# A change to a kernel

A Trainium2 kernel in Tile. Each change is traced through the code before it is run; then its result is given, and at the end why.

## The inputs

From the reference program:

~~~python
kernel_name = 'mk_xattn_seq_d2_seqx_r2_b4c051'
~~~

The reference program's inputs, by name, type and shape:

~~~text
x: float32 [4, 1024, 512]
ctx_1024: float32 [4, 64, 512]
L0_xattn_Wq_s: float32 [16, 512, 32]
L0_xattn_bq_s: float32 [16, 32]
L0_xattn_Wk_s: float32 [16, 512, 32]
L0_xattn_bk_s: float32 [16, 32]
L0_xattn_Wv_s: float32 [16, 512, 32]
L0_xattn_bv_s: float32 [16, 32]
L0_xattn_W1: float32 [512, 512]
L0_xattn_b1: float32 [512]
L0_xattn_g1: float32 [512]
L0_xattn_be1: float32 [512]
L0_xattn_Wq_c: float32 [16, 512, 32]
L0_xattn_bq_c: float32 [16, 32]
L0_xattn_Wk_c: float32 [16, 512, 32]
L0_xattn_bk_c: float32 [16, 32]
L0_xattn_Wv_c: float32 [16, 512, 32]
L0_xattn_bv_c: float32 [16, 32]
L0_xattn_W2: float32 [512, 512]
L0_xattn_b2: float32 [512]
L0_xattn_g2: float32 [512]
L0_xattn_be2: float32 [512]
L0_xattn_g3: float32 [512]
L0_xattn_be3: float32 [512]
L0_xattn_Wf1: float32 [512, 2048]
L0_xattn_bf1: float32 [2048]
L0_xattn_Wf2: float32 [2048, 512]
L0_xattn_bf2: float32 [512]
L1_xattn_Wt: float32 [512, 512]
L1_xattn_bt: float32 [512]
L1_xattn_Wv: float32 [512, 512]
L1_xattn_bv: float32 [512]
L1_xattn_Wg: float32 [512, 1024]
L1_xattn_bg: float32 [512]
L1_xattn_gamma: float32 [512]
L1_xattn_beta: float32 [512]
~~~

## The kernel

This version passes the check below. Parts that the changes do not touch are left out, as marked.

~~~python
import math
from contextlib import ExitStack
import concourse.bass as bass
import concourse.tile as tile
from concourse import mybir
from concourse._compat import with_exitstack
from concourse.masks import make_identity
F32 = mybir.dt.float32
FR = mybir.dt.float32r
AF = mybir.ActivationFunctionType
ALU = mybir.AluOpType
AX = mybir.AxisListType
PSUM = bass.MemoryType.PSUM
DRAM = bass.MemoryType.DRAM
P = 128
B, T, C, H = 4, 1024, 512, 16
# ... lines 17 to 19 left out
NC = C // P
NF = FF // P
TG = 512
NJ = TG // P
NG = T // TG
NT = T // P
# ... lines 26 to 31 left out
Z = {'eb0': ['st', 's', 'st'], 'eb1': ['s', 'st'], 'tn': 0, 'alf': 30, 'spf': 2, 'vo': 0, 'ring': 5, 'rq': 'scalar', 'pf': 30, 'gt': 0, 'ge': ['vector', 'scalar', 'gpsimd'], 'gw': 1, 'chain': [(0, 0), (0, 1)], 'wst': 1, 'p4f': 0.75, 'sp0': 1, 'a0': 1.5, 'dv1': [1, 3, 5, 7], 'sn': 0, 'stay2': 4, 'jm': 2, 'banks': ['tp', 'tp', 'mm', 'mm'], 'tail': 'g0 S g1 D t4 t5 g2 t6 t7 g3 g4 g5 g6 g7', 'za': [0, 0, 0, 0, 0, 0, 0, 1], 'ba': [0, 0, 0, 0, 0, 1, 1, 1], 'hp': 500, 'grp': 2, 'grp0': 0, 'lag': 1, 's': 4, 'f': 0, 'st': 3, 'av': 1, 'tpm': 's', 'den': 'st', 'main': 1.0, 'ahead0': 1.5, 'ahead1': 1.5, 'phi0': 10, 'phi1': 10, 'dv': [], 'mp': 2, 'ahead_l': 1.5, 'spread': 1, 'amg': 1, 'amt': 1, 'sa1': 1, 'w2l': 0, 'a2k': 16, 'a2': 5, 'a2s': 4, 'xp': 12, 'late': [0.38, 0.25, 0.12, 0.25], 'tpl': 6, 'fill': 1.0, 'so0': 10, 'so1': 20, 'so2': 0, 'den_at': 0, 'o3': [0, 3, 1, 2], 'o9': [0, 7, 1, 6, 2, 5, 4, 3], 'o5': [0, 5, 1, 4, 2, 3], 'o7': [0, 7, 2, 1, 3, 6, 4, 5], 'val': {(0, 1): (1, 0), (1, 1): (0, 1), (2, 0): (1, 1)}, 'lat': [0.2, 1.0, 0], 'pt': 7, 'per': 1, 'den_add': 'p', 'dve': 1}
# ... lines 33 to 36 left out
def raw(ap):
    return ap.bitcast(F32)
@with_exitstack
def decoder_then_fusion(ctx: ExitStack, tc: tile.TileContext, x, ctxT, cols, rows,
# ... lines 41 to 45 left out
    dram = ctx.enter_context(tc.tile_pool(name="dram", bufs=1, space=DRAM))
    def chunks(w):
        return w.rearrange("(c p) n -> p c n", p=P)
    def load_row(pool, name, eng=None):
        i = ROWS.index(name)
        t = pool.tile([P, C], F32, tag=f"row_{name}", name=f"row_{name}")
        (eng or nc.scalar).dma_start(t, rows[i : i + 1, :].to_broadcast([P, C]))
        return t
    def split(hi, lo, src, uid, lo_eng=None):
        latest["hi"] = nc.scalar.copy(hi, src).ins
        (lo_eng or nc.vector).tensor_tensor(lo, src, hi, ALU.subtract)
    def split_biased(hi, lo, src, bias):
        nc.scalar.activation(hi, src, AF.Identity, bias=bias)
        nc.vector.scalar_tensor_tensor(lo, src, bias, hi, ALU.add, ALU.subtract)
    def products(ps, a, b, n_terms, a_at, b_at, begun=False):
        last = n_terms - 1
        for c in range(n_terms):
            for k, (i, j) in enumerate(((0, 0), (0, 1), (1, 0))):
                nc.tensor.matmul(ps, a_at(a[i], c), b_at(b[j], c), start=not begun and c == 0 and k == 0,
                                 stop=c == last and k == 2)
    def product_steps(psum_of, a, b, a_at, b_at, width, end, bias=None):
        held = {}
# ... lines 68 to 71 left out
                    nc.tensor.matmul(held["ps"], *bias(), start=True, stop=False)
            for k, (i, j) in enumerate(((0, 0), (0, 1), (1, 0))):
                nc.tensor.matmul(held["ps"], a_at(a()[i], c), b_at(b()[j], c),
                                 start=not bias and c == 0 and k == 0, stop=c == NC - 1 and k == 2)
# ... lines 76 to 83 left out
        speed = [v for v, s in zip(speed or [1.0] * len(streams), streams) if s]
        sooner = [v for v, s in zip(sooner or [0] * len(streams), streams) if s]
        streams = [s for s in streams if s]
        left = [sum(t for t, _ in s) or 1 for s in streams]
        total, at = list(left), [0] * len(streams)
# ... lines 89 to 99 left out
    def behind(*engines):
        stack = ExitStack()
        for eng in engines:
            last = next(i for i in reversed(nc.cur_bb.bb.instructions) if i.engine == eng.engine)
            stack.enter_context(tc.issue_after(last))
        return stack
    ident = const.tile([P, P], F32, tag="ident", name="ident")
# ... lines 107 to 117 left out
    def col(name, c):
        at = COL_AT[name] + c
        return colv[:, at : at + 1]
# ... lines 121 to 126 left out
        rstd = small.tile([P, 1], F32, tag="rstd", name=f"rstd_{uid}")
        nc.gpsimd.tensor_scalar(rstd, mv[:, 1:2], 1.0, EPS, ALU.mult, ALU.add)
        latest["rstd"] = nc.gpsimd.tensor_tensor(rstd, rstd, neg_half, ALU.pow).ins
        return mv[:, 0:1], rstd
    def normalise(dst, src, uid):
        mean, rstd = moments(src, uid)
        nc.vector.tensor_scalar(dst, src, mean, rstd, ALU.subtract, ALU.mult)
    groups = [(b, n) for b in range(B) for n in range(NG)]
    def dram_tiles(name, keys, shape):
        return {k: dram.tile(shape, F32, tag=f"{name}_{'_'.join(map(str, k))}",
                             name=f"{name}_{'_'.join(map(str, k))}") for k in keys}
# ... lines 138 to 144 left out
    x2_dram = dram_tiles("x2", tiles_all, [P, C])
    x3_dram = dram_tiles("x3", tiles_all, [P, C])
    wm_dram = dram.tile([P, 2, NC, C], F32, tag="wm_d", name="wm_d")
    side_dram = dram.tile([3, B, C], F32, tag="side_d", name="side_d")
# ... lines 149 to 153 left out
        src = part.rearrange("p c (b s) -> p c b s", s=S)
# ... lines 155 to 158 left out
        src = t.rearrange("p (n r d) -> p n r d", r=2, d=DH)
# ... lines 160 to 171 left out
    def invert_steps(b, n, eng=nc.scalar):
        flat = "h (a t) -> (h a) t"
        held = {}
        def load():
            held["dens"] = small.tile([P, H * TG // P], F32, tag="dens", name=f"dens_x{b}_{n}", bufs=2)
            eng.dma_start(held["dens"], den_dram[b, n].rearrange(flat, t=H * TG // P))
# ... lines 178 to 187 left out
            def load():
                held["low"] = pool.tile([P, C], FR, tag="chunk", name=f"{name}_l_{c}", bufs=slots)
                nc.scalar.dma_start(raw(held["low"]), chunks(w)[:, c, :])
# ... lines 191 to 202 left out
        parts = [pool.tile([P, NC, C], FR, tag=f"{name}{k}", name=f"{name}{k}") for k in range(2)]
# ... lines 204 to 226 left out
        side = every(chunks(WvT), wgv, wt)
# ... lines 228 to 230 left out
        held = {}
# ... lines 232 to 235 left out
        def halve(pool, name, tag, c):
            if c == 0:
                held[name] = [pool.tile([P, NC, C], FR, tag=f"{tag}{k}", name=f"{name}{k}") for k in range(2)]
            hi, lo = held[name]
            stream.take(lambda src: split(hi[:, c], lo[:, c], src, f"{name}_{c}"))
# ... lines 241 to 247 left out
            out_row = rows_pool.tile([P, C], F32, tag="side", name=f"side_{uid}", bufs=2)
# ... lines 249 to 262 left out
            def step(c):
                if c == 0:
                    held["ps"] = psum(f"psp_{uid}")[:m]
                stream.take(lambda w: nc.tensor.matmul(held["ps"], held[a][:, c, :], w, start=c == 0, stop=c == NC - 1))
                if c == NC - 1:
                    put(held["ps"], m, bias, dst, uid)
# ... lines 269 to 322 left out
            def turn():
                ps = psum("pvt")
                for o in range(NC):
                    nc.tensor.transpose(ps[:, o * B : (o + 1) * B], held["row_v"][:B, o * P : (o + 1) * P],
                                        ident[:B, :B])
                vpT = rows_pool.tile([P, NC, B], F32, tag="vpT", name="vpT")
                nc.vector.tensor_copy(vpT.rearrange("p c b -> p (c b)"), ps[:, : NC * B])
                held["vpT"] = vpT
# ... lines 331 to 342 left out
    def self_attention(ph):
# ... lines 344 to 352 left out
        ptp = ph.enter_context(tc.tile_pool(name="pt_a", reuse_waits="tile", bufs=Z["pt"]))
        ps_s = ph.enter_context(tc.tile_pool(name="ps_s", reuse_waits="tile", bufs=Z["s"], space=PSUM))
        ps_st = ph.enter_context(tc.tile_pool(name="ps_st", reuse_waits="tile", bufs=Z["st"], space=PSUM)) if Z["st"] else None
        ps_av = ph.enter_context(tc.tile_pool(name="ps_av", reuse_waits="tile", bufs=Z["av"], space=PSUM))
        ps_f = ph.enter_context(tc.tile_pool(name="ps_f", reuse_waits="tile", bufs=Z["f"], space=PSUM)) if Z["f"] else None
        ps_of = {"s": (ps_s, "s"), "st": (ps_st, "st") if ps_st else (ps_s, "s"), "f": (ps_f, "f"), "av": (ps_av, "av")}
        ring = ph.enter_context(tc.tile_pool(name="ring_a", reuse_waits="tile", bufs=1))
# ... lines 360 to 362 left out
        wp = fronts_of.enter_context(tc.tile_pool(name="w_a", reuse_waits="tile", bufs=4))
        xp = fronts_of.enter_context(tc.tile_pool(name="xp_a", reuse_waits="tile", bufs=4))
        xnp = fronts_of.enter_context(tc.tile_pool(name="xn_a", reuse_waits="tile", bufs=1))
# ... lines 366 to 379 left out
        ones = cst.tile([P, DH], F32, tag="ones", name="ones")
# ... lines 381 to 390 left out
        xn = {}
# ... lines 392 to 394 left out
            def load(j):
                i = n * NJ + j
                t = xp.tile([P, C], F32, tag="x", name=f"x_{b}_{i}")
                nc.sync.dma_start(t, x[b, i * P : (i + 1) * P, :])
                normalise(t, t, f"{uid}_{j}")
                hs.append(t)
# ... lines 401 to 425 left out
        slices = {}
# ... lines 427 to 445 left out
            def load():
                if n == 0:
                    ws["v"] = weight_slice("v", half, C // 2)
            def end(ps, j):
                v = outp.tile([P, C // 2], F32, tag="vout", name=f"vout_{b}_{n}_{half}_{j}")
                nc.scalar.copy(v, ps)
                nc.sync.dma_start(v_dram[b,][:, n * NJ + j, half * (C // 2) : (half + 1) * (C // 2)], v)
# ... lines 453 to 463 left out
                def load(which=which):
                    if n == 0:
                        ws[which, g] = weight_slice(which, g, P)
# ... lines 467 to 517 left out
            def begin():
                held["top"] = small.tile([P, HG, NJ, NG], F32, tag="top", name=f"top_{u}", bufs=2)
                held["least"] = small.tile([P, HG, NJ], F32, tag="least", name=f"least_{u}", bufs=2)
# ... lines 521 to 567 left out
                st = ps_of["st"][0].tile([P, m, w], F32, tag=ps_of["st"][1], name=f"st_{u}_{kb}_{r}")
# ... lines 569 to 629 left out
                def end():
                    dens = outp.tile([P, TG], F32, tag="dens", name=f"dens_{u}", bufs=1)
                    nc.scalar.copy(dens, den)
                    for n in range(NG):
                        if shared := columns(tiles, n):
                            nc.sync.dma_start(den_dram[b, n][g * HG : (g + 1) * HG, shared[1]],
                                              dens[::DH, shared[0]])
# ... lines 637 to 653 left out
        pieces = []
# ... lines 655 to 679 left out
        pieces[AHEAD] = pieces[2] + pieces[3] + loads(2, 0) + pieces[AHEAD][:k]
        early_banks[:] = ["s"]
        current = []
        def switch(name):
            def step():
                while current:
                    current.pop().__exit__(None, None, None)
                if name:
                    current.append(tc.tile_pool(name=name, bufs=1, reuse_waits="tile"))
                    step.pool = current[-1].__enter__()
            step.tile = lambda *a, **kw: step.pool.tile(*a, **kw)
            return step
        def late_steps():
            rows_pool = ph.enter_context(tc.tile_pool(name="rows_a", bufs=1, reuse_waits="tile"))
# ... lines 694 to 696 left out
            for name, part, wait in [parts[i] for i in ((0, 2, 1) if Z["vo"] else (0, 1, 2))]:
# ... lines 698 to 700 left out
                if Z["spread"]:
                    part = [(wait * 10000 / lead, f) for _, f in part[:lead]] + part[lead:]
                else:
                    part.insert(lead, (wait * 10000, lambda: None))
# ... lines 705 to 710 left out
        def in_turn(step):
            with behind(nc.scalar, nc.vector):
                step()
# ... lines 714 to 716 left out
        for i, pair in enumerate(split_steps(ring, Z["ring"])):
            apart(2 * NC + i, *pair)
        pieces[Z["pf"]].append((0, prefetch))
        for i, step in enumerate(clear_steps(mask[:, : HG * S])):
# ... lines 721 to 723 left out
        begun = []
# ... lines 725 to 751 left out
        first, others, end = tail()
# ... lines 753 to 757 left out
    def cross_attention(ph):
        def pool(name, bufs=1, **kw):
            return ph.enter_context(tc.tile_pool(name=f"{name}_x", bufs=bufs, reuse_waits="tile", **kw))
        w1p, rowp, hp, wqp, xnp, wts = pool("w1"), pool("row"), pool("hp", 4), pool("wq"), pool("xn"), pool("wts")
        sap, avp, xp = pool("sa", side="right"), pool("av", 2, side="right"), pool("xp", Z["xp"], side="right")
        ps_mm = ph.enter_context(tc.tile_pool(name="ps_mm_x", reuse_waits="tile", bufs=3, space=PSUM))
        ps_tp = ph.enter_context(tc.tile_pool(name="ps_tp_x", reuse_waits="tile", bufs=1, space=PSUM))
        ps_av = ph.enter_context(tc.tile_pool(name="ps_av_x", reuse_waits="tile", bufs=2, space=PSUM))
        ps_sc = ph.enter_context(tc.tile_pool(name="ps_sc_x", reuse_waits="tile", bufs=2, space=PSUM))
        def psum(name):
            return ps_mm.tile([P, TG], F32, tag="mm", name=name)
# ... lines 769 to 778 left out
        ptp = ph.enter_context(tc.tile_pool(name="pt_x", reuse_waits="tile", bufs=3))
        big = ph.enter_context(tc.tile_pool(name="big_x", reuse_waits="tile", bufs=1))
        def parts_of(name, uid, bufs=1):
# ... lines 782 to 785 left out
        def self_parts(b, n):
            uid = f"x{b}_{n}"
            def begin():
                if b == B - 1:
                    for step in invert_steps(b, n, nc.sync):
                        step()
                sas[b, n] = parts_of("qT", uid, 2) if Z["sa1"] and (b, n) == groups[1] else parts_of("sa", uid)
            def divide(g):
                inv = avp.tile([P, TG], F32, tag="inv", name=f"inv_{uid}_{g}")
                src = inv_dram[b, n].rearrange("(g r) t -> g r t", r=HG)
# ... lines 796 to 804 left out
        def self_end(b, n):
            uid = f"x{b}_{n}"
            xs, hs, held = [], [], {}
            def load(j):
                i = n * NJ + j
                t = xp.tile([P, C], F32, tag="x", name=f"x_{uid}_{j}")
                nc.sync.dma_start(t, x[b, i * P : (i + 1) * P, :])
                if (b, n) not in BY_ROWS:
                    nc.gpsimd.tensor_tensor(t, t, b1, ALU.add)
                xs.append(t)
# ... lines 815 to 820 left out
            def turn(c):
# ... lines 822 to 824 left out
                xn = held["xn"]
                tp = psum(f"tpn_{uid}_{c}")
# ... lines 827 to 833 left out
            loads = [(0, lambda j=j: load(j)) for j in range(NJ)]
# ... lines 835 to 840 left out
            turns = [(TG, lambda c=c: turn(c)) for c in range(NC)]
# ... lines 842 to 848 left out
        def cross(b, n):
            xs, qT = state[b, n]
# ... lines 851 to 853 left out
            def scores(j, half):
# ... lines 855 to 865 left out
                if half:
                    nc.vector.tensor_scalar(top, top, QSCALE, None, ALU.mult)
                    for h in range(HH):
                        nc.scalar.activation(pr[:, h], sc[:, h], AF.Exp, scale=-QSCALE,
                                             bias=top[:, h : h + 1], accum_out=den[:, h : h + 1])
# ... lines 871 to 878 left out
            def turn(j, half):
                uid = f"c{b}_{n * NJ + j}_{half}"
                pr = held.pop((j, half)).rearrange("p h s -> p (h s)")
                tp = ps_tp.tile([P, TG], F32, tag="tp", name=f"tpp_{uid}")
# ... lines 883 to 907 left out
            def project(j):
                return product_steps(lambda: ps_av.tile([P, C], F32, tag="av", name=f"po_c{b}_{n * NJ + j}"),
# ... lines 910 to 927 left out
        ends = [self_end(*at) for at in groups] + [([], [], [], [])] * 3
# ... lines 929 to 935 left out
        def load_context(b):
            eng = nc.sync if b else nc.scalar
# ... lines 938 to 940 left out
        gate = ExitStack()
        k = Z["a2k"]
        run(ends[1][1][:k])
        if Z["a2"] == 5:
# ... lines 945 to 948 left out
            if Z["gt"] == 1:
                gate = behind(*(getattr(nc, e) for e in Z["ge"]))
# ... lines 951 to 953 left out
        if Z["gt"] == 2:
            gate = behind(*(getattr(nc, e) for e in Z["ge"]))
        w2 = []
# ... lines 957 to 967 left out
                run(ends[2][0])
            run(ends[1][2])
        for k, at in enumerate(groups):
            later = list(ends[k + 1][3]) + ends[k + 2][2]
            for i, step in enumerate(ends[k + 3][0]):
                later.insert(2 * i, step)
            steps = cross(*at)
# ... lines 975 to 1136 stand in the diff
            cp = coupling[b]
# ... lines 1138 to 1154 stand in the diff
            nc.vector.tensor_scalar(rw, rw, inv, None, ALU.mult)
            rows_at["rw"] = rw
            for k, name in enumerate(("vision", "vgate")):
# ... lines 1158 to 1183 stand in the diff
            rw = rows_at["rw"][:, i : i + 1]
            nc.vector.scalar_tensor_tensor(gate, rows_at["vgate"], rw, gate, ALU.mult, ALU.add)
            nc.scalar.activation(gate, gate, AF.Sigmoid)
            nc.vector.scalar_tensor_tensor(gate, gate, rw, rows_at["vision"], ALU.mult, ALU.mult)
            nc.vector.tensor_tensor(gate, gate, z, ALU.add)
            mean, rstd = moments(gate, f"o{b}_{i}")
            if by == "P":
                shift = small.tile([P, 1], F32, tag="shift", name=f"shift_o{b}_{i}", bufs=2)
                nc.gpsimd.tensor_scalar(shift, mean, rstd, -1.0, ALU.mult, ALU.mult)
                nc.scalar.activation(g, gate, AF.Identity, bias=shift, scale=rstd)
                nc.gpsimd.tensor_tensor(g, g, rows_at["gamma"], ALU.mult)
                nc.gpsimd.tensor_tensor(g, g, rows_at["beta"], ALU.add)
            else:
                nc.vector.scalar_tensor_tensor(g, gate, mean, rows_at["gamma"], ALU.subtract, ALU.mult)
                if by == "M":
                    nc.scalar.activation(g, g, AF.Copy, scale=rstd)
                    nc.gpsimd.tensor_tensor(g, g, rows_at["beta"], ALU.add)
# ... lines 1201 to 1224 stand in the diff
                if item in "SD":
                    behind.close()
                    behind.enter_context(tc.issue_after(spread if item == "S" else summed))
# ... lines 1228 to 1249 stand in the diff
                nc.sync.dma_start(raw(rows_at["wm"][k]), wm_dram[:, k])
            rows_at["gamma"], rows_at["beta"] = load_row(t2, "gamma"), load_row(t2, "beta")
            rows_at["a0"] = t2.tile([P, B], F32, tag="a0", name="a0")
# ... lines 1253 to 1289 stand in the diff
_OUT = (B, T, C)
def kernel(**inputs):
    import numpy as np
    import concourse.bacc as bacc
    from concourse.bass_utils import run_bass_kernel_spmd as run
    a = {k: np.asarray(v) for k, v in inputs.items()}
    l0 = {k[len("L0_xattn_"):]: v for k, v in a.items() if k.startswith("L0_xattn_")}
# ... lines 1297 to 1314 left out
    args = [nc.dram_tensor(k, v.shape, mybir.dt.from_np(v.dtype), kind="ExternalInput").ap()
            for k, v in arrays.items()]
    args.append(nc.dram_tensor("out_0", _OUT, F32, kind="ExternalOutput").ap())
# ... lines 1318 to 1321 left out
~~~

## The check

Each version is built for the chip and then run in the instruction-level simulator with its race detector on. The run must end, and the outputs must be finite and agree with the reference within bounds. A version can fail by a data race, a semaphore race, a deadlock, NaN or inf, wrong values, a read of memory that it has not written, or a refusal by the build. The simulator fills memory that was never written with NaN and refuses most reads of bytes that still belong to an earlier tile. Tile gives a tile its slot at its first write; tiles of one tag take their slots in the order in which the code first writes them, while other ready work may be reordered; a deadlock over slots is found when the kernel is built.

## Change 1, to the kernel above

~~~diff
--- before.py
+++ after.py
@@ -975,162 +975,244 @@
             if k == 0 and Z["w2l"]:
                 steps.insert(Z["w2l"], (0, load_w2))
             run(steps, ends[k + 2][1] + later, speed=(1.5,1.0))
+    PRODUCTS = ("X11", "T1", "T2", "X21", "T3", "X22", "T4")
+    NPR = len(PRODUCTS)
+    HC = NC // 2
+    NP = NF // 2
+    RC = 4
     coupling = [const.tile([P, NT], F32, tag=f"coupling_{b}", name=f"coupling_{b}") for b in range(B)]
     gate_dram = dram_tiles("gd", tiles_all, [P, C])
+    wp_dram = dram_tiles("wpd", [(p, i) for p in range(NP) for i in range(NPR)], [P, 2, HC, P])
+    w2f_dram = dram_tiles("w2fd", [(f,) for f in range(NF)], [P, 2, C])
     def feed_forward(ph):
         def pool(name, bufs=1, **kw):
             return ph.enter_context(tc.tile_pool(name=f"{name}_f", bufs=bufs, reuse_waits="tile", **kw))
-        xp, xnp, gz, t512 = pool("xp", 4), pool("xn"), pool("gz", 4), pool("t512", 2)
-        ps_mm = [pool(f"mm{k}", space=PSUM) for k in range(2)]
-        ps_tp = [pool(f"tp{k}", space=PSUM) for k in range(2)]
-        ps_acc = pool("acc", 4, space=PSUM)
-        turn_of = {"mm": 0, "tp": 0}
-        def bank(kind, name):
-            pools = {"mm": ps_mm, "tp": ps_tp}[kind]
-            turn_of[kind] += 1
-            return pools[turn_of[kind] % 2].tile([P, TG], F32, tag=kind, name=name)
-        def psum_tp(name):
-            return bank("tp", name)
-        rows_at = {}
-        STAY = {1: 12, 2: Z["stay2"]}
-        kept_pools = {(w, f): pool(f"wf{w}_{f}") for f in range(NF) for w in (1, 2) if f < STAY[w]}
-        wp = pool("w", 2)
-        kept, slices = {}, {}
-        def weight(which, f):
-            if (which, f) in kept:
-                return kept[which, f]
-            stay = f < STAY[which]
-            t = (kept_pools[which, f] if stay else wp).tile([P, 2, C], FR, tag=f"wf{which}", name=f"wf{which}_{f}")
-            if (which, f) in slices:
-                nc.sync.dma_start(raw(t), slices[which, f])
+        tok, wp, t3 = pool("tok", 10), pool("wp", 6), pool("t3", 6)
+        xin = {name: pool(f"in{name}") for name in ("X11", "T1")}
+        xin |= {name: pool(f"in{name}", side="right") for name in ("T2", "X21", "T3")}
+        xin |= {name: pool(f"in{name}") for name in ("X22", "T4")}
+        hsp, hfp, w2p, yp = pool("hs", 4), pool("hf", 6), pool("w2", RC), pool("y", NT + 1)
+        ps_acc = pool("acc", NJ, space=PSUM)
+        ps_mm = pool("mm", 4, space=PSUM)
+        def bank(name):
+            return ps_mm.tile([P, TG], F32, tag="mm", name=name)
+        def token_tile(name):
+            return tok.tile([P, C], F32, tag="t", name=name)
+        rows_at, ys = {}, {}
+        def operand(name, uid):
+            return xin[name].tile([P, 2, HC, TG], FR, tag=name, name=f"in{name}_{uid}")
+        stages, sums = {}, {}
+        def load_stages(p):
+            for f in (2 * p, 2 * p + 1):
+                st = stages[f] = token_tile(f"st_wf1_{f}").rearrange("p (c h) -> p c h", c=NC)
+                nc.scalar.dma_start(st, chunks(Wf1)[:, :, f * P : (f + 1) * P])
+        def sum_stages(p):
+            one, two = stages[2 * p], stages[2 * p + 1]
+            low, high = slice(0, HC), slice(HC, NC)
+            a, b = [token_tile(f"sw{k}_{p}").rearrange("p (k c h) -> p k c h", k=2, c=HC) for k in range(2)]
+            nc.vector.tensor_tensor(a[:, 0], two[:, low], two[:, high], ALU.add)
+            nc.vector.tensor_tensor(a[:, 1], a[:, 0], one[:, low], ALU.subtract)
+            nc.gpsimd.tensor_tensor(b[:, 0], one[:, low], two[:, low], ALU.subtract)
+            nc.vector.tensor_tensor(b[:, 1], one[:, high], a[:, 1], ALU.subtract)
+            sums[p] = {"X11": one[:, low], "T1": a[:, 0], "T2": a[:, 1], "X21": one[:, high],
+                       "T3": b[:, 0], "X22": b[:, 1], "T4": two[:, high]}
+        pieces = [(b, p, i) for b in range(B) for p in range(NP) for i in range(NPR)]
+        made = {}
+        def piece(k):
+            if k >= len(pieces):
+                return
+            b, p, i = pieces[k]
+            name = PRODUCTS[i]
+            t = made[k] = wp.tile([P, 2, HC, P], FR, tag="wp", name=f"wp_{b}_{p}_{i}")
+            if b:
+                nc.sync.dma_start(raw(t), wp_dram[p, i])
+                return
+            if i == 0:
+                sum_stages(p)
+                if p + 1 < NP:
+                    load_stages(p + 1)
+            src = sums[p][name]
+            if name == "T4":
+                nc.scalar.mul(t[:, 0], src, -1.0)
+                nc.vector.scalar_tensor_tensor(t[:, 1], src, -1.0, raw(t[:, 0]), ALU.mult, ALU.subtract)
+            else:
+                nc.scalar.copy(t[:, 0], src)
+                nc.vector.tensor_tensor(t[:, 1], src, raw(t[:, 0]), ALU.subtract)
+            nc.sync.dma_start(wp_dram[p, i], raw(t))
+        w2s = {}
+        def weight2(b, f):
+            if f >= NF:
+                b, f = b + 1, f - NF
+            if b == B:
+                return
+            t = w2s[b, f] = w2p.tile([P, 2, C], FR, tag="w2", name=f"wf2_{b}_{f}")
+            if b:
+                nc.sync.dma_start(raw(t), w2f_dram[f,])
+                return
+            st = token_tile(f"st_wf2_{f}")
+            nc.sync.dma_start(st, Wf2[f * P : (f + 1) * P, :])
+            split(t[:, 0], t[:, 1], st, f"wf2_{f}")
+            nc.sync.dma_start(w2f_dram[f,], raw(t))
+        def front(b):
+            xs, ops, held = {}, {}, {}
+            def load(i):
+                t = xs[i] = token_tile(f"h_f{b}_{i}")
+                nc.sync.dma_start(t, x2_dram[b, i])
+                normalise(t, t, f"f{b}_{i}")
+            def turned(n, c):
+                tp = bank(f"tpn_f{b}_{n}_{c}")
+                for j in range(NJ):
+                    nc.tensor.transpose(tp[:, j * P : (j + 1) * P],
+                                        xs[n * NJ + j][:, c * P : (c + 1) * P], ident)
+                return tp
+            def scaled(dst, tp, c):
+                nc.scalar.activation(dst, tp, AF.Identity, bias=col("be3", c), scale=col("g3", c))
+            def room(name, c):
+                return t3.tile([P, TG], F32, tag="t3", name=f"{name}_{b}_{c}")
+            def parts(name, c, src, low_by=None):
+                if c == 0:
+                    ops[name] = operand(name, b)
+                split(ops[name][:, 0, c], ops[name][:, 1, c], src, f"{name}_{b}_{c}", low_by)
+            def x12(c):
+                held["x12", c] = room("x12", c)
+                scaled(held["x12", c], turned(1, c), c)
+            def x11(c):
+                tp = turned(0, c)
+                scaled(tp, tp, c)
+                parts("X11", c, tp)
+                t1 = held["t1", c] = room("t1", c)
+                nc.vector.tensor_tensor(t1, held["x12", c], tp, ALU.subtract)
+                parts("T1", c, t1, nc.gpsimd)
+            def x22(c):
+                tp = turned(1, HC + c)
+                scaled(tp, tp, HC + c)
+                t2 = held["t2", c] = room("t2", c)
+                nc.vector.tensor_tensor(t2, tp, held["t1", c], ALU.subtract)
+                parts("T2", c, t2, nc.gpsimd)
+                t = held["x12", c]
+                nc.vector.tensor_tensor(t, tp, t, ALU.subtract)
+                parts("T3", c, t, nc.gpsimd)
+                parts("X22", c, tp)
+            def x21(c):
+                tp = turned(0, HC + c)
+                scaled(tp, tp, HC + c)
+                parts("X21", c, tp)
+                t4 = room("t4", c)
+                nc.vector.tensor_tensor(t4, held["t2", c], tp, ALU.subtract)
+                parts("T4", c, t4, nc.gpsimd)
+            return ([(C, lambda i=i: load(i)) for i in range(NT)],
+                    [(TG, lambda f=f, c=c: f(c)) for f in (x12, x11, x22, x21) for c in range(HC)], ops)
+        hidden = {}
+        def first(b, p, ops):
+            one, two = 2 * p, 2 * p + 1
+            ps, tmp = {}, {}
+            def room(name, src, f):
+                t = tmp[name] = t3.tile([P, TG], F32, tag="t3", name=f"{name}_{b}_{p}")
+                nc.scalar.activation(t, src, AF.Identity, bias=col("bf1", f))
+            def hs(f):
+                t = hidden[b, 0, f] = hsp.tile([P, 2, TG], FR, tag="hs", name=f"hs_{b}_0_{f}")
                 return t
-            st = gz.tile([P, C], F32, tag="g", name=f"st_wf{which}_{f}")
-            eng = nc.scalar if which == 1 else nc.sync
-            if which == 1:
-                eng.dma_start(st.rearrange("p (c h) -> p c h", c=NC),
-                              chunks(Wf1)[:, :, f * P : (f + 1) * P])
-            else:
-                eng.dma_start(st, Wf2[f * P : (f + 1) * P, :])
-            split(t[:, 0], t[:, 1], st, f"wf{which}_{f}")
-            if stay:
-                kept[which, f] = t
-            else:
-                slices[which, f] = dram.tile([P, 2, C], F32, tag=f"wf{which}d{f}", name=f"wf{which}d{f}")
-                nc.sync.dma_start(slices[which, f], raw(t))
-            return t
-        def input_parts(n, name):
-            pool, tag = ((xnp, "xn"), (t2, "late"))[n]
-            return [pool.tile([P, NC, TG], FR, tag=f"{tag}{k}", name=f"{name}{k}") for k in range(2)]
-        def front(b, n):
-            uid = f"f{b}_{n}"
-            hs, held = [], {}
-            def load(j):
-                t = xp.tile([P, C], F32, tag="x", name=f"h_{uid}_{j}")
-                nc.sync.dma_start(t, x2_dram[b, n * NJ + j])
-                normalise(t, t, f"{uid}_{j}")
-                hs.append(t)
-            def turn(c):
-                if c == 0:
-                    held["xn"] = input_parts(n, f"xn_{uid}_")
-                xn = held["xn"]
-                tp = psum_tp(f"tpn_{uid}_{c}")
-                for j, t in enumerate(hs):
-                    nc.tensor.transpose(tp[:, j * P : (j + 1) * P], t[:, c * P : (c + 1) * P], ident)
-                nc.scalar.activation(tp, tp, AF.Identity, bias=col("be3", c), scale=col("g3", c))
-                split(xn[0][:, c, :], xn[1][:, c, :], tp, f"{uid}_{c}")
-            return ([(C, lambda j=j: load(j)) for j in range(NJ)],
-                    [(TG, lambda c=c: turn(c)) for c in range(NC)], held)
-        ys, early = {}, []
-        def at_end(b):
-            return b == B - 1
-        def kept_tiles(b):
-            return range(NT - NJ, NT) if at_end(b) else ()
-        def feed(b, n, xn):
-            uid = f"f{b}_{n}"
-            held, w, acc, done = {}, {}, [], []
-            def begin():
-                if n == 0:
-                    rows_at["agree"] = t512.tile([P, C], F32, tag="agree", name=f"agree_{b}", bufs=1)
-                    nc.sync.dma_start(rows_at["agree"], side_dram[2, b : b + 1, :].to_broadcast([P, C]))
-                for j in range(NJ):
-                    y = xp.tile([P, C], F32, tag="y", name=f"y_{uid}_{j}", bufs=5)
-                    nc.sync.dma_start(y, x2_dram[b, n * NJ + j])
-                    nc.gpsimd.tensor_tensor(y, y, bf2, ALU.add)
-                    ys[b, n * NJ + j] = y
-            def hidden(ps, f):
-                nc.scalar.activation(ps, ps, AF.Relu, bias=col("bf1", f))
-                parts = [t512.tile([P, TG], FR, tag=f"hs{i}", name=f"hs{i}_{uid}_{f}") for i in range(2)]
-                split(parts[0], parts[1], ps, f"h_{uid}_{f}")
-                held[f] = parts
-            def first(f):
-                def load():
-                    w[1, f] = weight(1, f).rearrange("p k (c h) -> p k c h", c=NC)
-                    w[2, f] = weight(2, f)
-                return [(0, load)] + product_steps(
-                    lambda: bank("mm", f"ph_{uid}_{f}"),
-                    lambda: [w[1, f][:, 0], w[1, f][:, 1]], lambda: xn["xn"],
-                    lambda w, c: w[:, c, :], lambda t, c: t[:, c, :], TG, lambda ps: hidden(ps, f))
-            def second(f):
-                def step(j):
-                    if f == 0:
-                        acc.append(ps_acc.tile([P, C], F32, tag="acc", name=f"acc_{uid}_{j}"))
-                    last = f == NF - 1
-                    with tc.issue_after(done[-1]) if done else ExitStack():
-                        for m, (i0, i1) in enumerate(((0, 0), (0, 1), (1, 0))):
-                            mm = nc.tensor.matmul(acc[j], held[f][i0][:, j * P : (j + 1) * P], w[2, f][:, i1],
-                                                  start=f == 0 and m == 0, stop=last and m == 2)
-                    if last:
-                        if Z["jm"] and (b, n) == groups[-1]:
-                            done.append(mm.ins)
-                        end(j)
-                return [(3 * C, lambda j=j: step(j)) for j in range(NJ)]
-            def end(j):
-                i = n * NJ + j
-                y = ys[b, i]
-                nc.vector.tensor_tensor(y, acc[j], y, ALU.add)
-                if i not in kept_tiles(b):
+            def other(src, add, f):
+                t = hidden[b, 1, f] = hfp.tile([P, TG], F32, tag="hf", name=f"hf_{b}_{f}")
+                nc.vector.tensor_tensor(t, src, add, ALU.add)
+            def after_p2():
+                nc.vector.tensor_tensor(ps["a"], ps["a"], tmp["p1"], ALU.add)
+                relu_parts(hs(one), ps["a"])
+            def after_p4():
+                t = hs(two)
+                nc.scalar.activation(ps["b"], ps["b"], AF.Relu, bias=col("bf1", two))
+                split(t[:, 0], t[:, 1], ps["b"], f"h_{b}_0_{two}")
+            plan = [("b", True, lambda: room("p1", ps["b"], one)),
+                    ("c", True, lambda: room("p5", ps["c"], two)),
+                    ("b", False, lambda: room("p16", ps["b"], one)),
+                    ("a", True, after_p2),
+                    ("b", False, lambda: other(ps["b"], tmp["p5"], two)),
+                    ("c", False, lambda: other(ps["c"], tmp["p16"], one)),
+                    ("b", False, after_p4)]
+            def step(i):
+                k, begins, after = plan[i]
+                if begins:
+                    ps[k] = bank(f"ph{k}_{b}_{p}")
+                n = (b * NP + p) * NPR + i
+                w, x = made.pop(n), ops[PRODUCTS[i]]
+                for c in range(HC):
+                    for m, (q, r) in enumerate(((0, 0), (0, 1), (1, 0))):
+                        nc.tensor.matmul(ps[k], w[:, q, c], x[:, r, c], start=begins and c == 0 and m == 0,
+                                         stop=c == HC - 1 and m == 2)
+                after()
+                piece(n + 6)
+            return [(6 * TG, lambda i=i: step(i)) for i in range(NPR)]
+        def relu_parts(t, src):
+            nc.scalar.activation(t[:, 0], src, AF.Relu)
+            nc.vector.scalar_tensor_tensor(t[:, 1], src, 0.0, raw(t[:, 0]), ALU.max, ALU.subtract)
+        accs, done = {}, []
+        def second(b, n, f, apart=False):
+            begins, ends = f % RC == 0, f % RC == RC - 1
+            def step(j):
+                if begins:
+                    accs[j] = ps_acc.tile([P, C], F32, tag="acc", name=f"acc_{b}_{n}_{f}_{j}")
+                with tc.issue_after(done[-1]) if done else ExitStack():
+                    for m, (q, r) in enumerate(((0, 0), (0, 1), (1, 0))):
+                        mm = nc.tensor.matmul(accs[j], hidden[b, n, f][:, q, j * P : (j + 1) * P], w2s[b, f][:, r],
+                                              start=begins and m == 0, stop=ends and m == 2)
+                if ends:
+                    if apart:
+                        done.append(mm.ins)
+                    drain(b, n * NJ + j, accs[j], f == NF - 1)
+                if j == NJ - 1 and n == NG - 1:
+                    weight2(b, f + RC)
+            return [(3 * C, lambda j=j: step(j)) for j in range(NJ)]
+        def drain(b, i, acc, last):
+            y = ys[b, i]
+            nc.vector.tensor_tensor(y, acc, y, ALU.add)
+            if last:
+                if b < B - 1:
                     nc.sync.dma_start(x3_dram[b, i], y)
-                junk = t512.tile([P, C], F32, tag="junk", name=f"junk_{uid}_{j}")
-                nc.vector.tensor_tensor_reduce(junk, y, rows_at["agree"], 1.0, 0.0, ALU.mult, ALU.add,
+                nc.vector.tensor_tensor_reduce(acc, y, rows_at["agree"], 1.0, 0.0, ALU.mult, ALU.add,
                                                coupling[b][:, i : i + 1])
-            def others(turns, ahead):
-                steps = [(0, begin)]
-                together = NF - (Z["jm"] if (b, n) == groups[-1] else 0)
-                turn_at = dict(zip(range(NF - NC - 1, NF - 1), turns))
-                def in_turn(step):
-                    with behind(nc.tensor):
-                        step()
-                for f in range(1, NF + 1):
-                    steps += first(f) if f < NF else ahead
-                    if f in turn_at:
-                        t, turn = turn_at[f]
-                        steps.append((t, lambda turn=turn: in_turn(turn)))
-                    if f <= together:
-                        steps += second(f - 1)
-                late = [second(f) for f in range(together, NF)]
-                return steps + [step for j in range(NJ) for step in [l[j] for l in late]]
-            return first(0), others
+        def halve(b, f):
+            def step():
+                t = hsp.tile([P, 2, TG], FR, tag="hs", name=f"hs_{b}_1_{f}")
+                relu_parts(t, hidden[b, 1, f])
+                hidden[b, 1, f] = t
+            return (0, step)
+        def sums_first(b, p):
+            return second(b, 0, 2 * p) + second(b, 0, 2 * p + 1)
+        def sums_second(b, r, part):
+            f = r * RC + 2 * part
+            if part == 0:
+                return ([halve(b, f), halve(b, f + 1)] + second(b, 1, f) + [halve(b, f + 2)]
+                        + second(b, 1, f + 1) + [halve(b, f + 3)])
+            if b == B - 1 and r == NF // RC - 1:
+                pair = second(b, 1, f), second(b, 1, f + 1, apart=True)
+                return [s[j] for j in range(NJ) for s in pair]
+            return second(b, 1, f) + second(b, 1, f + 1)
+        def residual(b, i):
+            y = ys[b, i] = yp.tile([P, C], F32, tag="y", name=f"y_{b}_{i}")
+            nc.sync.dma_start(y, x2_dram[b, i])
+            nc.gpsimd.tensor_tensor(y, y, bf2, ALU.add)
+        def load_agree(b):
+            rows_at["agree"] = t2.tile([P, C], F32, tag="agree", name=f"agree_{b}")
+            nc.sync.dma_start(rows_at["agree"], side_dram[2, b : b + 1, :].to_broadcast([P, C]))
         def turned(b, i, xT):
-            uid = f"o{b}_{i}"
-            tp = bank("mm" if i in kept_tiles(b) else "tp", f"tp_{uid}")
+            tp = bank(f"tp_o{b}_{i}")
             for c in range(NC):
                 nc.tensor.transpose(tp[:, c * P : (c + 1) * P], ys[b, i][:, c * P : (c + 1) * P], ident)
-            split(*xT, tp.rearrange("p (c q) -> p c q", c=NC), uid)
-        def gates(b, n):
+            split(*xT, tp.rearrange("p (c q) -> p c q", c=NC), f"o{b}_{i}")
+        def gates(b, tiles):
             steps = []
-            for j in range(NJ):
-                i, held = n * NJ + j, {}
+            for i in tiles:
+                held = {}
                 uid = f"o{b}_{i}"
                 def turn(i=i, held=held, uid=uid):
-                    held["xT"] = [t2.tile([P, NC, P], FR, tag=f"xT{k}", name=f"xT{k}_{uid}", bufs=2)
-                                  for k in range(2)]
+                    held["xT"] = [t2.tile([P, NC, P], FR, tag=f"xT{k}", name=f"xT{k}_{uid}") for k in range(2)]
                     turned(b, i, held["xT"])
                 def end(ps, i=i, uid=uid):
-                    gp = t2.tile([P, C], F32, tag="gp", name=f"gp_{uid}")
+                    gp = token_tile(f"gp_{uid}")
                     nc.vector.tensor_tensor(gp, ps, rows_at["gb"], ALU.add)
                     nc.sync.dma_start(gate_dram[b, i], gp)
                 steps += [(2 * C, turn)] + product_steps(
-                    lambda uid=uid: psum_tp(f"pg_{uid}"), lambda held=held: held["xT"],
+                    lambda uid=uid: bank(f"pg_{uid}"), lambda held=held: held["xT"],
                     lambda: rows_at["wm"], lambda t, c: t[:, c, :], lambda w, c: w[:, c, :], C, end)
             return steps
         def routing(b):
@@ -1138,17 +1220,17 @@
             nc.vector.tensor_scalar(cp, cp, rows_at["a0"][:, b : b + 1], 2.0, ALU.add, ALU.mult)
             top = small.tile([P, 1], F32, tag="topr", name=f"topr_{b}", bufs=2)
             nc.vector.tensor_reduce(top, cp, AX.X, ALU.max)
-            ps = psum_tp(f"psr_{b}")
+            ps = bank(f"psr_{b}")
             nc.tensor.transpose(ps[:1, :P], top, ident)
             top1 = small.tile([1, 1], F32, tag="topr1", name=f"topr1_{b}", bufs=2)
             nc.vector.tensor_reduce(top1, ps[:1, :P], AX.X, ALU.max, negate=True)
-            ps = psum_tp(f"psb_{b}")
+            ps = bank(f"psb_{b}")
             spread = nc.tensor.matmul(ps[:, :1], rows_at["ones"][:1, :], top1, start=True, stop=True)
             nc.vector.tensor_copy(top, ps[:, :1])
             rw = small.tile([P, NT], F32, tag="rw", name=f"rw_{b}", bufs=2)
             den = small.tile([P, 1], F32, tag="denr", name=f"denr_{b}", bufs=2)
             nc.scalar.activation(rw, cp, AF.Exp, bias=top, accum_out=den)
-            ps = psum_tp(f"psd_{b}")
+            ps = bank(f"psd_{b}")
             summed = nc.tensor.matmul(ps[:, :1], rows_at["ones"], den, start=True, stop=True)
             inv = small.tile([P, 1], F32, tag="invr", name=f"invr_{b}", bufs=2)
             nc.vector.reciprocal(inv, ps[:, :1])
@@ -1158,26 +1240,20 @@
                 rows_at[name] = t2.tile([P, C], F32, tag=name, name=f"{name}_{b}")
                 nc.sync.dma_start(rows_at[name], side_dram[k, b : b + 1, :].to_broadcast([P, C]))
             return spread.ins, summed.ins
-        def fetch(b, i):
-            g, z = [gz.tile([P, C], F32, tag=tag, name=f"{tag}_o{b}_{i}") for tag in "gz"]
+        def fuse(b, i):
+            uid = f"o{b}_{i}"
+            g, z = token_tile(f"g_{uid}"), token_tile(f"z_{uid}")
             nc.sync.dma_start(g, gate_dram[b, i])
             nc.sync.dma_start(z, x3_dram[b, i])
-            return g, g, z
-        def fuse(b, i, gate, g, z, z_eng=None, at_once=False, sooner=0):
-            uid = f"o{b}_{i}"
             rw = rows_at["rw"][:, i : i + 1]
-            with tc.high_priority(offset=sooner) if sooner else ExitStack():
-                nc.vector.scalar_tensor_tensor(g, rows_at["vgate"], rw, gate, ALU.mult, ALU.add)
-                nc.scalar.activation(g, g, AF.Sigmoid)
-                nc.vector.scalar_tensor_tensor(g, rows_at["vision"], rw, g, ALU.mult, ALU.mult)
-                (z_eng or nc.gpsimd).tensor_tensor(g, g, z, ALU.add)
-                mean, rstd = moments(g, uid)
+            nc.vector.scalar_tensor_tensor(g, rows_at["vgate"], rw, g, ALU.mult, ALU.add)
+            nc.scalar.activation(g, g, AF.Sigmoid)
+            nc.vector.scalar_tensor_tensor(g, rows_at["vision"], rw, g, ALU.mult, ALU.mult)
+            nc.gpsimd.tensor_tensor(g, g, z, ALU.add)
+            mean, rstd = moments(g, uid)
             nc.vector.scalar_tensor_tensor(g, g, mean, rows_at["gamma"], ALU.subtract, ALU.mult)
-            if at_once:
-                nc.vector.scalar_tensor_tensor(g, g, rstd, rows_at["beta"], ALU.mult, ALU.add)
-            else:
-                nc.scalar.activation(g, g, AF.Copy, scale=rstd)
-                nc.gpsimd.tensor_tensor(g, g, rows_at["beta"], ALU.add)
+            nc.scalar.activation(g, g, AF.Copy, scale=rstd)
+            nc.gpsimd.tensor_tensor(g, g, rows_at["beta"], ALU.add)
             nc.sync.dma_start(out[b, i * P : (i + 1) * P, :], g)
         AT_END = "PPPPMMVV"
         def fuse_in_place(b, i, gate, g, z, by):
@@ -1201,24 +1277,25 @@
                 else:
                     nc.vector.scalar_tensor_tensor(g, g, rstd, rows_at["beta"], ALU.mult, ALU.add)
             nc.sync.dma_start(out[b, i * P : (i + 1) * P, :], g)
+        end_rooms = {}
+        def end_room(k):
+            names = PRODUCTS[:4]
+            end_rooms[k] = [operand(name, f"end{k}").rearrange("p a c t -> p (a c) t")
+                            for name in names[2 * k : 2 * k + 2]]
+        def end_parts(i):
+            at = slice(i % NJ * P, (i % NJ + 1) * P)
+            return [t[:, :, at] for t in end_rooms[i // NJ]]
         def finish():
             b = B - 1
-            zs = []
-            for i in range(NT - NJ):
-                z = gz.tile([P, C], F32, tag="z", name=f"z_o{b}_{i}")
-                nc.sync.dma_start(z, x3_dram[b, i])
-                zs.append(z)
-            zs += [ys[b, i] for i in range(NT - NJ, NT)]
             spread, summed = routing(b)
-            late = input_parts(1, "xTl")
-            at = [slice(j * P, (j + 1) * P) for j in range(NJ)]
-            xTs = [[t[:, :, s] for t in early] for s in at] + [[t[:, :, s] for t in late] for s in at]
+            end_room(1)
             gs = {}
             def gate(i):
-                kind = ["acc"] * NJ + Z["banks"]
-                ps = ps_acc.tile([P, C], F32, tag="acc", name=f"pg_o{b}_{i}") if i < NJ else bank(kind[i], f"pg_o{b}_{i}")
+                ps = (ps_acc.tile([P, C], F32, tag="acc", name=f"pg_o{b}_{i}") if i < NJ
+                      else bank(f"pg_o{b}_{i}"))
                 nc.tensor.matmul(ps, rows_at["ones_r"], rows_at["gb_r"], start=True, stop=False)
-                products(ps, xTs[i], rows_at["wm"], NC, lambda t, c: t[:, c, :], lambda w, c: w[:, c, :], begun=True)
+                products(ps, end_parts(i), rows_at["wm"], NC, lambda t, c: t[:, c, :], lambda w, c: w[:, c, :],
+                         begun=True)
                 gs[i] = ps
             behind = ExitStack()
             for item in Z["tail"].split():
@@ -1228,22 +1305,12 @@
                 elif item[0] == "g":
                     gate(int(item[1]))
                 else:
-                    i = int(item[1])
-                    turned(b, i, xTs[i])
+                    turned(b, int(item[1]), end_parts(int(item[1])))
             behind.close()
             for i in range(NT):
-                g = (gz if i % 2 else xp).tile([P, C], F32, tag="g" if i % 2 else "x", name=f"g_o{b}_{i}")
+                g = token_tile(f"g_o{b}_{i}")
                 with tc.high_priority(offset=30) if i == NT - 1 else ExitStack():
-                    fuse_in_place(b, i, gs[i], g, zs[i], AT_END[i])
-        t2 = pool("t2")
-        bf2 = load_row(t2, "bf2")
-        loads, turns, xn = front(*groups[0])
-        run(loads + turns)
-        begun, others = feed(*groups[0], xn)
-        loads, turns, xn = front(*groups[1])
-        ahead, others_next = feed(*groups[1], xn)
-        run(begun + others(turns, ahead), loads, speed=(1.0, 2.0))
-        others = others_next
+                    fuse_in_place(b, i, gs[i], g, ys[b, i], AT_END[i])
         def constants():
             rows_at["wm"] = [t2.tile([P, NC, C], FR, tag=f"wm{k}", name=f"wm{k}") for k in range(2)]
             for k in range(2):
@@ -1253,37 +1320,60 @@
             nc.sync.dma_start(rows_at["a0"], agree0_dram.to_broadcast([P, B]))
             rows_at["gb"] = t2.tile([P, C], F32, tag="gb", name="gb")
             nc.sync.dma_start(rows_at["gb"], gate_bias_dram.to_broadcast([P, C]))
+            rows_at["ones"] = t2.tile([P, P], F32, tag="ones", name="ones_g")
+            nc.gpsimd.memset(rows_at["ones"], 1.0)
+        def bias_rows():
             rows_at["ones_r"] = t2.tile([2, P], FR, tag="ones_r", name="ones_r")
             nc.gpsimd.memset(raw(rows_at["ones_r"]), 1.0)
-            gb = rows_at["gb_r"] = t2.tile([2, C], FR, tag="gbr", name="gbr")
-            low = t2.tile([1, C], FR, tag="gbl", name="gbl")
+            gb = rows_at["gb_r"] = xin["T3"].tile([P, 2, HC, TG], FR, tag="T3", name="gbr")
+            gb = rows_at["gb_r"] = gb[:2, 0, 0, :]
+            low = xin["X22"].tile([P, 2, HC, TG], FR, tag="X22", name="gbl")[:1, 0, 0, :]
             nc.vector.tensor_copy(gb[:1], rows_at["gb"][:1])
-            nc.vector.tensor_tensor(low, rows_at["gb"][:1], gb[:1], ALU.subtract)
+            nc.vector.tensor_tensor(low, rows_at["gb"][:1], raw(gb[:1]), ALU.subtract)
             nc.sync.dma_start(raw(gb[1:]), raw(low))
-            rows_at["ones"] = t2.tile([P, P], F32, tag="ones", name="ones_g")
-            nc.gpsimd.memset(rows_at["ones"], 1.0)
-        constants()
-        fused = []
-        for k in range(1, len(groups) + 1):
-            b, n = groups[k - 1]
-            side = gates(b, n)
-            if k == len(groups) - 1:
-                side = [(0, lambda: early.extend(input_parts(0, "xTe")))]
-                side += [(2 * C, lambda i=i: turned(b, i, [t[:, :, i * P : (i + 1) * P] for t in early]))
-                         for i in range(NJ)]
-            if n == NG - 1 and k < len(groups):
-                side.append((C, lambda b=b: routing(b)))
-                fused = [(2 * C, lambda b=b, i=i: fuse(b, i, *fetch(b, i))) for i in range(NT)]
-            if k == len(groups):
+        load_stages(0)
+        loads, turns, ops = front(0)
+        run(loads[:NJ])
+        for k in range(6):
+            piece(k)
+        run(loads[NJ:])
+        run(turns)
+        t2 = pool("t2")
+        bf2 = load_row(t2, "bf2")
+        for f in range(RC):
+            weight2(0, f)
+        held = []
+        for b in range(B):
+            g = lambda *tiles: gates(b - 1, tiles) if b else []
+            fu = lambda *tiles: [(2 * C, lambda b=b, i=i: fuse(b - 1, i)) for i in tiles] if b else []
+            ry = lambda n: [(C, lambda b=b, i=i: residual(b, i)) for i in range(n * NJ, (n + 1) * NJ)]
+            ro = [(C, lambda b=b: routing(b - 1))] if b else []
+            if b:
+                run(first(b, 0, ops), held, g(0, 1, 2, 3))
+            else:
+                run(first(b, 0, ops))
+                constants()
+            run(first(b, 1, ops), sums_first(b, 0), ry(0) + g(4, 5))
+            run(first(b, 2, ops), sums_first(b, 1) + sums_second(b, 0, 0) + sums_second(b, 0, 1),
+                g(6, 7) + ry(1) + ro + fu(0))
+            run(first(b, 3, ops), sums_first(b, 2), fu(1))
+            run(first(b, 4, ops), sums_first(b, 3) + sums_second(b, 1, 0) + sums_second(b, 1, 1), fu(2, 3, 4))
+            run(first(b, 5, ops), sums_first(b, 4), fu(5))
+            loads, turns, next_ops = front(b + 1) if b + 1 < B else ([], [], None)
+            run(first(b, 6, ops), sums_first(b, 5) + sums_second(b, 2, 0) + sums_second(b, 2, 1),
+                fu(6, 7) + [(0, lambda b=b: load_agree(b))] + loads[:2])
+            run(first(b, 7, ops), sums_first(b, 6), loads[2:] + turns[:4])
+            if b + 1 < B:
+                run(sums_first(b, 7) + sums_second(b, 3, 0), turns[4:])
+                held = sums_second(b, 3, 1)
+                ops = next_ops
+            else:
+                bias_rows()
+                end_room(0)
+                run(sums_first(b, 7))
+                run(sums_second(b, 3, 0) + sums_second(b, 3, 1),
+                    [(2 * C, lambda i=i: turned(b, i, end_parts(i))) for i in range(NJ)])
                 finish()
-                break
-            held_over, now, fused = ([], fused[:3], fused[3:]) if n == NG - 1 else (fused, [], [])
-            loads, turns, ahead, others_next = [], [], [], None
-            if k + 1 < len(groups):
-                loads, turns, xn = front(*groups[k + 1])
-                ahead, others_next = feed(*groups[k + 1], xn)
-            run(others(turns, ahead), held_over + loads + side + now, speed=(1.0, 1.3))
-            others = others_next
     for phase in (self_attention, cross_attention, feed_forward):
         with ExitStack() as ph:
             phase(ph)
~~~

### Trace

1. Hunks in order.
   - Hunk 1a adds `PRODUCTS`, `HC`=2, `NP`, `RC`=4 and the DRAM tiles `wpd` and `w2fd`.
   - Hunk 1b replaces the pools: `tok` 10 (tag `t`), `wp` 6, `t3` 6, seven `xin` pools, `hs` 4, `hf` 6, `w2` 4, `y` 9, and PSUM `acc` 4 and `mm` 4.
   - Hunk 1c adds `load_stages`, `sum_stages`, `piece`, `weight2`, `front`, `first`, `second`, `drain`, `halve`, `residual` and `load_agree`. The seven-product scheme replaces the plain first matmul.
   - Hunk 2 moves the routing banks to `mm`.
   - Hunk 3 merges `fetch` into `fuse`, on `tok` tiles.
   - Hunk 4 puts the final transposed tiles into `xin` pools.
   - Hunk 6 moves the bias rows into `xin["T3"]` and `xin["X22"]` and adds a new driver over `b`.

2. PSUM. `acc` 4 plus `mm` 4, each a [128, 512] F32 tile of one 2 KiB bank, gives 8 banks. The Trainium skill's PSUM page gives 8 banks per partition, so this fits exactly.

3. SBUF of the printed pools, per partition: `tok` 20 KiB, `wp` 12, `t3` 12, `xin` 7 × 8 = 56, `hs` 16, `hf` 12, `w2` 16, `y` 18, a sum of 162 KiB. `t2` adds about 35 KiB. The `const` and `small` pools are partly left out, so the total cannot be formed; no finding here.

4. Is the algebra right? Weights: T1 = two_lo+two_hi, T2 = T1−one_lo, T3 = one_lo−two_lo, X22 slot = one_hi−T2, T4 = −two_hi. Inputs: T1 = x12−x11, T2 = x22−t1, T3 = x22−x12, X21 slot = x21, T4 = t2−x21. Bank `b` takes X11 (`p1`), then T2 on top (`p16`), then T3, then T4. Bank `a` takes X21 and adds `p1`, giving one_lo·x11 + one_hi·x21, which is correct for the first half. Bank `c` takes T1 (`p5`), then X22, and adds `p16`. This is the Winograd pattern. `bf1` enters once through `p1` for `one`, once through `p5` for `other(..., two)`, once through `p16` for the other half of `one`, and once in `after_p4`. Consistent.

5. Accumulators. `second` starts at f%4==0 and stops at f%4==3. Order: n=0 with f=0..3 over `sums_first(b,0)` and `sums_first(b,1)`, then n=1 with f=0..3 in `sums_second(b,0,·)`. Four banks are drained before the next four open. Closed by `drain(b, n * NJ + j, ...)` under `if ends`.

6. `hs`, 4 slots, during `first(b,2)`: two from p=1 and up to two from p=2. `halve` for f=0 and 1 follows both p=1 consumers, and f=2 and 3 follow the consumer of one predecessor each. In code order the peak is 3. `hf`: p=0 and 1 hold 4 and p=2 adds 2; the halves free them. Both close.

7. `y`, 9 slots. `ry(0)` of image b is written after `g(0..3)` has read four old tiles: 4 old + 4 new. `ry(1)` follows `g(4,5)` and `g(6,7)`. Closes. `agree` is loaded in the p=6 run and first read at f==15.

8. `tok`, 10 slots, at the start of the phase. Is the opening sequence within 10? First writes in code order are:
   - `load_stages(0)`: st0, st1 (2 tiles).
   - `run(loads[:NJ])`: x0..x3 (6).
   - `piece(0)` calls `sum_stages(0)`: sw0, sw1 (8), then `load_stages(p + 1)`: st2, st3 (10).
   - `piece(1)`..`piece(5)` take no `tok` tile.
   - `run(loads[NJ:])`: x4..x7, four more, 14 in all.

   So four of the first ten must be released before x7 is written.

9. Which are released by then? The map is `"X11": one[:, low]`, `"T1": a[:, 0]`, `"T2": a[:, 1]`, `"X21": one[:, high]`, `"T3": b[:, 0]`, `"X22": b[:, 1]`, `"T4": two[:, high]`. Pieces 0..5 cover X11 to X22. st0 is finished after piece 3, sw0 after piece 2 (and the reads in `sum_stages`), sw1 after piece 5. st1 is `two`; its last reader is T4, piece 6, and `for k in range(6)` stops at piece 5. st2 and st3 wait for the pieces of p=1. x0..x3 are read by `turned(0, ...)` in x11 and x21. Held: st1, st2, st3, x0..x3, seven. Three slots remain, so x4, x5 and x6 get them and x7 does not.

10. Can st1 or an x tile be freed by work the scheduler pulls ahead of x7?
   - Piece 6 needs a seventh `wp` slot out of 6. The first six tiles are read by `first(0,0)`, so a slot frees only after a `step` matmul. That matmul needs an `mm` bank for `phb`.
   - `mm` tiles are first written in the order x12 c0, c1, x11 c0, c1, x22 c0, c1, x21 c0, c1, `phb`. The first four take the four banks.
   - The x12 banks are released after `scaled(held["x12", c], turned(1, c), c)`, whose fourth transpose reads `xs[7]`.
   - The x11 banks are released after `nc.vector.tensor_tensor(t1, held["x12", c], tp, ...)`, which needs the x12 result and so x7.
   - x22 therefore gets no bank, nor do x21 and `phb`. x0..x3 are not released because x21 still has to read them. st2 and st3 need p=1 pieces, after piece 6 in `wp` order.

   The cycle is x7 → slot of st1 (or x0..x3) → piece 6 (or x21) → an `mm` bank → x12 → x7.

11. Could a tile be released early, or the queue of x7 differ? The DMA into x7 is `nc.sync.dma_start(t, x2_dram[b, i])` on a whole tile, and a release depends on all accessors of the earlier tile, piece 6 included. No other tag or pool serves `token_tile`. The count does not rest on timing: 7 held + 4 = 11 against 10.

12. Remaining places. In later images pieces come from `wp_dram`, with no stages, so the eight x tiles face only gate and fuse tiles. At the end eight `g_o` tiles fit 10. `gbr` and `gbl` are written whole on their used rows before `gb[1:]` is read. Nothing there is met earlier.

13. Weighing: the one fault found is the slot cycle on tag `t` in the first steps of the phase, the same on every schedule. The forecast is that the build finds a deadlock when x7 can never get a slot.

Verdict before the run: it deadlocks (chance of passing: 6 in 100).

### Result

The version deadlocked.

~~~text
DeadlockException: Deadlock detected!
Tile wp_0_0_6_16439 (needed by I-16440, InstActivation from kernel.py::1036) is waiting for a slot of tag 'wp' of pool 'wp_f' (bufs=6); all of that tag's slots are held by wp_0_0_0_16228, wp_0_0_1_16242, wp_0_0_2_16246, wp_0_0_3_16250, wp_0_0_4_16254, wp_0_0_5_16258.
Tile h_f0_7_16292 (needed by I-16293, InstDMACopy from kernel.py::1060) is waiting for a slot of tag 't' of pool 'tok_f' (bufs=10); all of that tag's slots are held by h_f0_0_16188, h_f0_1_16198, h_f0_2_16208, h_f0_3_16218, h_f0_4_16262, h_f0_5_16272, h_f0_6_16282, st_wf1_1_16186, st_wf1_2_16235, st_wf1_3_16237.
Tile tpn_f0_1_2_16342 (needed by I-16343, InstMatmult from kernel.py::1065) is waiting for a slot of tag 'mm' of pool 'mm_f' (bufs=4); all of that tag's slots are held by tpn_f0_0_0_16316, tpn_f0_0_1_16330, tpn_f0_1_0_16303, tpn_f0_1_1_16310.
Tile y_1_1_18218 (needed by I-18219, InstDMACopy from kernel.py::1192) is waiting for a slot of tag 'y' of pool 'y_f' (bufs=9); all of that tag's slots are held by y_0_0_16562, y_0_1_16596, y_0_2_16633, y_0_3_16666, y_0_4_16702, y_0_5_16749, y_0_6_16817, y_0_7_16871, y_1_0_18215.
Tile agree_1_19305 (needed by I-19306, InstDMACopy from kernel.py::1196) is waiting for a slot of tag 'agree' of pool 't2_f' (bufs=1); all of that tag's slots are held by agree_0_17414.
Tile vision_1_20357 (needed by I-20358, InstDMACopy from kernel.py::1241) is waiting for a slot of tag 'vision' of pool 't2_f' (bufs=1); all of that tag's slots are held by vision_0_18618.
Tile vgate_1_20359 (needed by I-20360, InstDMACopy from kernel.py::1241) is waiting for a slot of tag 'vgate' of pool 't2_f' (bufs=1); all of that tag's slots are held by vgate_0_18620.
If the tiles on a line above must be live at the same time, raise bufs= for their tag or give some of them another tag.
  line 1408, in kernel: with tile.TileContext(nc, schedule_with_timeline_sim=True) as tc:
~~~

## Why change 1 failed

Another version passed the same check. Against the failing version (the hunks that bear on the fault; one other is left out):

~~~diff
--- before.py
+++ after.py
@@ -1002,14 +1002,16 @@
         def operand(name, uid):
             return xin[name].tile([P, 2, HC, TG], FR, tag=name, name=f"in{name}_{uid}")
         stages, sums = {}, {}
+        def stage_tile(p, name):
+            return token_tile(name) if p else yp.tile([P, C], F32, tag="y", name=name)
         def load_stages(p):
             for f in (2 * p, 2 * p + 1):
-                st = stages[f] = token_tile(f"st_wf1_{f}").rearrange("p (c h) -> p c h", c=NC)
+                st = stages[f] = stage_tile(p, f"st_wf1_{f}").rearrange("p (c h) -> p c h", c=NC)
                 nc.scalar.dma_start(st, chunks(Wf1)[:, :, f * P : (f + 1) * P])
         def sum_stages(p):
             one, two = stages[2 * p], stages[2 * p + 1]
             low, high = slice(0, HC), slice(HC, NC)
-            a, b = [token_tile(f"sw{k}_{p}").rearrange("p (k c h) -> p k c h", k=2, c=HC) for k in range(2)]
+            a, b = [stage_tile(p, f"sw{k}_{p}").rearrange("p (k c h) -> p k c h", k=2, c=HC) for k in range(2)]
             nc.vector.tensor_tensor(a[:, 0], two[:, low], two[:, high], ALU.add)
             nc.vector.tensor_tensor(a[:, 1], a[:, 0], one[:, low], ALU.subtract)
             nc.gpsimd.tensor_tensor(b[:, 0], one[:, low], two[:, low], ALU.subtract)
~~~

The build's deadlock message reports h_f0_7 waiting for a slot of tag `t` of `tok_f`, with `bufs=10`. First writes in code order:
- `load_stages(0)` takes two tiles, st0 and st1.
- `run(loads[:NJ])` takes four, x0 to x3.
- `piece(0)` takes four: sw0, sw1, then st2 and st3 through `load_stages(p + 1)`.
- `run(loads[NJ:])` asks for four more, 14 in all.

Pieces 0 to 5 free only three: st0, sw0 and sw1. The message lists the other seven plus h_f0_4 to h_f0_6 as holders, so h_f0_7 has no slot.

st1 waits for piece 6 (`"T4": two[:, high]`). That needs a seventh `wp` slot, freed only by matmuls of `first(0, 0)`. These need an `mm` bank, but the four listed holders are the `x12` and `x11` turns, and `turned(1, c)` reads `xs[7]`. This closes the cycle. The `y`, `agree`, `vision` and `vgate` lines are likely downstream waits.

In the repair, `stage_tile` puts the four p=0 tiles in `yp`. Tag `t` then holds eight x tiles plus st2 and st3, exactly 10, so the cycle is cured. The deciding rule, slots at first write in code order, comes from the check's description; the holders come from the message.

On a chip. The build stops while the instructions are being ordered, so no program exists and nothing reaches a chip.

The trace in hindsight. The forecast was right. Steps 8 to 10 decided it: 14 requests, three releases, and a cycle through `wp` and `mm`; the message lists the same ten `t` holders, six `wp` holders and four `mm` holders.

Step 12 is false in "the eight x tiles face only gate and fuse tiles". Image 1's tiles are loaded in the b=0 runs of `first(b, 6, ops)` and `first(b, 7, ops)`. No gate or fuse step exists there; they share tag `t` with st_wf2_12 to st_wf2_15 and the p=7 stages and sums. In the printed hunk `stage_tile` still sends every p above 0 to `token_tile`, and the repaired version passes.

Step 3 left its total open; the build got as far as ordering instructions.

To carry over. When a change puts staging tiles and input tiles on one tag, count first writes in code order against `bufs`, and for each tile still held check whether its last reader waits, through other tags, on the tile that cannot get a slot.
